# Filler matmuls in the sparse windows and a tighter schedule for the last three batches

A Trainium2 kernel in raw Bass, reviewed for correctness before it was run.

## The reference

~~~python
import numpy as np
import jax
import jax.numpy as jnp
def _softmax(x, axis=-1):
    return jax.nn.softmax(x, axis=axis)
def _gelu(x):
    return jax.nn.gelu(x, approximate=True)
def _silu(x):
    return jax.nn.silu(x)
def _sigmoid(x):
    return jax.nn.sigmoid(x)
def _layernorm(x, axis=-1, eps=1e-05):
    m = jnp.mean(x, axis=axis, keepdims=True)
    v = jnp.var(x, axis=axis, keepdims=True)
    return (x - m) / jnp.sqrt(v + eps)
def _scatter_add(tgt, idx, src, axis=0):
    return tgt.at[idx].add(src)
def _segment_sum(src, seg, n):
    return jax.ops.segment_sum(src, seg, n)
kernel_name = 'mk_macaron_d2_jaxref_r8_d0eea1'
def setup_inputs(seed: int=0):
    np.random.seed(seed)
    _w = jnp.asarray
    def _L0_attn_setup():
        import jax, jax.numpy as jnp
        import numpy as np
        H = 128
        NH = 16
        HD = H // NH
        BETA = 1.0
        STEPS = 2
        EPS_NORM = 1e-12
        EPS_LN = 1e-05
        def _l2norm(x):
            n = jnp.linalg.norm(x, axis=-1, keepdims=True)
            return x / jnp.maximum(n, EPS_NORM)
        key = jax.random.key(seed)
        ks = jax.random.split(key, 10)
        s = 1.0 / np.sqrt(H)
        return {'hidden_states': jax.random.normal(ks[0], (2, 256, H), jnp.float32), 'Wq': jax.random.normal(ks[1], (H, H), jnp.float32) * s, 'bq': jnp.zeros((H,), jnp.float32), 'Wk': jax.random.normal(ks[2], (H, H), jnp.float32) * s, 'bk': jnp.zeros((H,), jnp.float32), 'Wv': jax.random.normal(ks[3], (H, H), jnp.float32) * s, 'bv': jnp.zeros((H,), jnp.float32), 'Wo': jax.random.normal(ks[4], (H, H), jnp.float32) * s, 'bo': jnp.zeros((H,), jnp.float32), 'ln_w': jnp.ones((H,), jnp.float32), 'ln_b': jnp.zeros((H,), jnp.float32)}
    _L0_attn_in = _L0_attn_setup()
    def _L0_ffn_setup():
        import jax, jax.numpy as jnp
        import numpy as np
        key = jax.random.key(seed)
        k1, k2, k3, k4, k5 = jax.random.split(key, 5)
        d_in, d_out, r = (128, 128, 32)
        x = jax.random.normal(k1, (8, 1024, d_in), dtype=jnp.float32)
        W = jax.random.normal(k2, (d_out, d_in), dtype=jnp.float32) * (1.0 / np.sqrt(d_in))
        b = jax.random.normal(k3, (d_out,), dtype=jnp.float32) * 0.01
        V_r = jax.random.normal(k4, (d_in, r), dtype=jnp.float32) * (1.0 / np.sqrt(d_in))
        C = jax.random.normal(k5, (d_out, r), dtype=jnp.float32) * (1.0 / np.sqrt(r))
        return {'x': x, 'W': W, 'b': b, 'V_r': V_r, 'C': C}
    _L0_ffn_in = _L0_ffn_setup()
    def _L1_attn_setup():
        import jax, jax.numpy as jnp
        import numpy as np
        import math
        DIM = 128
        NUM_HEADS = 16
        HEAD_DIM = DIM // NUM_HEADS
        BLOCK_SIZE = 64
        def _block_mask(src_blocks, tgt_blocks, num_blocks):
            i = jnp.arange(num_blocks)[:, None]
            j = jnp.arange(num_blocks)[None, :]
            band = jnp.abs(i - j) <= 1
            glob = (j == 0) | (j == num_blocks - 1)
            bm = band | glob
            bm = bm.at[src_blocks, tgt_blocks].set(True)
            return bm
        key = jax.random.key(seed)
        ks = jax.random.split(key, 12)
        B, S = (2, 256)
        x = jax.random.normal(ks[0], (B, S, DIM), dtype=jnp.float32)
        scale = 0.02
        Wq = jax.random.normal(ks[1], (DIM, DIM), dtype=jnp.float32) * scale
        bq = jnp.zeros((DIM,), dtype=jnp.float32)
        Wk = jax.random.normal(ks[2], (DIM, DIM), dtype=jnp.float32) * scale
        bk = jnp.zeros((DIM,), dtype=jnp.float32)
        Wv = jax.random.normal(ks[3], (DIM, DIM), dtype=jnp.float32) * scale
        bv = jnp.zeros((DIM,), dtype=jnp.float32)
        Wo = jax.random.normal(ks[4], (DIM, DIM), dtype=jnp.float32) * scale
        bo = jnp.zeros((DIM,), dtype=jnp.float32)
        num_blocks = S // BLOCK_SIZE
        src_blocks = jax.random.randint(ks[5], (3,), 0, num_blocks, dtype=jnp.int32)
        tgt_blocks = jax.random.randint(ks[6], (3,), 0, num_blocks, dtype=jnp.int32)
        return {'x': x, 'Wq': Wq, 'bq': bq, 'Wk': Wk, 'bk': bk, 'Wv': Wv, 'bv': bv, 'Wo': Wo, 'bo': bo, 'src_blocks': src_blocks, 'tgt_blocks': tgt_blocks}
    _L1_attn_in = _L1_attn_setup()
    def _L1_ffn_setup():
        import jax, jax.numpy as jnp
        import numpy as np
        DIM = 128
        HIDDEN = 128
        NUM_EXPERTS = 8
        TOP_K = 2
        key = jax.random.key(seed)
        ks = jax.random.split(key, 8)
        std = 0.02
        x = jax.random.normal(ks[0], (2, 128, DIM), dtype=jnp.float32)
        gate_w = jax.random.normal(ks[1], (NUM_EXPERTS, DIM), dtype=jnp.float32) * std
        w1 = jax.random.normal(ks[2], (NUM_EXPERTS, DIM, HIDDEN), dtype=jnp.float32) * std
        w2 = jax.random.normal(ks[3], (NUM_EXPERTS, HIDDEN, DIM), dtype=jnp.float32) * std
        w3 = jax.random.normal(ks[4], (NUM_EXPERTS, DIM, HIDDEN), dtype=jnp.float32) * std
        w1s = jax.random.normal(ks[5], (1, DIM, HIDDEN), dtype=jnp.float32) * std
        w2s = jax.random.normal(ks[6], (1, HIDDEN, DIM), dtype=jnp.float32) * std
        w3s = jax.random.normal(ks[7], (1, DIM, HIDDEN), dtype=jnp.float32) * std
        return {'x': x, 'gate_w': gate_w, 'w1': w1, 'w2': w2, 'w3': w3, 'w1s': w1s, 'w2s': w2s, 'w3s': w3s}
    _L1_ffn_in = _L1_ffn_setup()
    _d = {'L0_attn_hidden_states': _L0_attn_in['hidden_states'], 'L0_attn_Wq': _L0_attn_in['Wq'], 'L0_attn_bq': _L0_attn_in['bq'], 'L0_attn_Wk': _L0_attn_in['Wk'], 'L0_attn_bk': _L0_attn_in['bk'], 'L0_attn_Wv': _L0_attn_in['Wv'], 'L0_attn_bv': _L0_attn_in['bv'], 'L0_attn_Wo': _L0_attn_in['Wo'], 'L0_attn_bo': _L0_attn_in['bo'], 'L0_attn_ln_w': _L0_attn_in['ln_w'], 'L0_attn_ln_b': _L0_attn_in['ln_b'], 'L0_ffn_W': _L0_ffn_in['W'], 'L0_ffn_b': _L0_ffn_in['b'], 'L0_ffn_V_r': _L0_ffn_in['V_r'], 'L0_ffn_C': _L0_ffn_in['C'], 'L1_attn_Wq': _L1_attn_in['Wq'], 'L1_attn_bq': _L1_attn_in['bq'], 'L1_attn_Wk': _L1_attn_in['Wk'], 'L1_attn_bk': _L1_attn_in['bk'], 'L1_attn_Wv': _L1_attn_in['Wv'], 'L1_attn_bv': _L1_attn_in['bv'], 'L1_attn_Wo': _L1_attn_in['Wo'], 'L1_attn_bo': _L1_attn_in['bo'], 'L1_attn_src_blocks': _L1_attn_in['src_blocks'], 'L1_attn_tgt_blocks': _L1_attn_in['tgt_blocks'], 'L1_ffn_gate_w': _L1_ffn_in['gate_w'], 'L1_ffn_w1': _L1_ffn_in['w1'], 'L1_ffn_w2': _L1_ffn_in['w2'], 'L1_ffn_w3': _L1_ffn_in['w3'], 'L1_ffn_w1s': _L1_ffn_in['w1s'], 'L1_ffn_w2s': _L1_ffn_in['w2s'], 'L1_ffn_w3s': _L1_ffn_in['w3s']}
    _x0 = _d['L0_attn_hidden_states']
    _d['L0_attn_hidden_states'] = jax.random.normal(jax.random.fold_in(jax.random.key(seed), 1), (16, 512, 128), dtype=_x0.dtype)
    del _x0
    return _d
def reference(L0_attn_hidden_states, L0_attn_Wq, L0_attn_bq, L0_attn_Wk, L0_attn_bk, L0_attn_Wv, L0_attn_bv, L0_attn_Wo, L0_attn_bo, L0_attn_ln_w, L0_attn_ln_b, L0_ffn_W, L0_ffn_b, L0_ffn_V_r, L0_ffn_C, L1_attn_Wq, L1_attn_bq, L1_attn_Wk, L1_attn_bk, L1_attn_Wv, L1_attn_bv, L1_attn_Wo, L1_attn_bo, L1_attn_src_blocks, L1_attn_tgt_blocks, L1_ffn_gate_w, L1_ffn_w1, L1_ffn_w2, L1_ffn_w3, L1_ffn_w1s, L1_ffn_w2s, L1_ffn_w3s):
    def _L0_attn_ref(hidden_states, Wq, bq, Wk, bk, Wv, bv, Wo, bo, ln_w, ln_b):
        import jax, jax.numpy as jnp
        import numpy as np
        H = 128
        NH = 16
        HD = H // NH
        BETA = 1.0
        STEPS = 2
        EPS_NORM = 1e-12
        EPS_LN = 1e-05
        def _l2norm(x):
            n = jnp.linalg.norm(x, axis=-1, keepdims=True)
            return x / jnp.maximum(n, EPS_NORM)
        B, S, _ = hidden_states.shape
        residual = hidden_states
        mu = jnp.mean(hidden_states, axis=-1, keepdims=True)
        var = jnp.mean(jnp.square(hidden_states - mu), axis=-1, keepdims=True)
        x = (hidden_states - mu) * jax.lax.rsqrt(var + EPS_LN) * ln_w + ln_b
        q = (x @ Wq + bq).reshape(B, S, NH, HD)
        k = (x @ Wk + bk).reshape(B, S, NH, HD)
        v = (x @ Wv + bv).reshape(B, S, NH, HD)
        q = _l2norm(q)
        k = _l2norm(k)
        state = q
        for _ in range(STEPS):
            sim = jnp.einsum('bqhd,bkhd->bqhk', state, k)
            att = jax.nn.softmax(BETA * sim, axis=-1)
            state = jnp.einsum('bqhk,bkhd->bqhd', att, v)
        o = state.reshape(B, S, H) @ Wo + bo
        return residual + o
    def _L0_ffn_ref(x, W, b, V_r, C):
        import jax, jax.numpy as jnp
        import numpy as np
        base = jnp.einsum('bsd,od->bso', x, W) + b
        correction = jnp.einsum('bsr,or->bso', jnp.einsum('bsd,dr->bsr', x, V_r), C)
        return base + correction
    def _L1_attn_ref(x, Wq, bq, Wk, bk, Wv, bv, Wo, bo, src_blocks, tgt_blocks):
        import jax, jax.numpy as jnp
        import numpy as np
        import math
        DIM = 128
        NUM_HEADS = 16
        HEAD_DIM = DIM // NUM_HEADS
        BLOCK_SIZE = 64
        def _block_mask(src_blocks, tgt_blocks, num_blocks):
            i = jnp.arange(num_blocks)[:, None]
            j = jnp.arange(num_blocks)[None, :]
            band = jnp.abs(i - j) <= 1
            glob = (j == 0) | (j == num_blocks - 1)
            bm = band | glob
            bm = bm.at[src_blocks, tgt_blocks].set(True)
            return bm
        B, S, _ = x.shape
        nb = S // BLOCK_SIZE
        q = (x @ Wq.T + bq).reshape(B, NUM_HEADS, S, HEAD_DIM)
        k = (x @ Wk.T + bk).reshape(B, NUM_HEADS, S, HEAD_DIM)
        v = (x @ Wv.T + bv).reshape(B, NUM_HEADS, S, HEAD_DIM)
        bm = _block_mask(src_blocks, tgt_blocks, nb)
        mask = jnp.repeat(jnp.repeat(bm, BLOCK_SIZE, axis=0), BLOCK_SIZE, axis=1)
        scores = jnp.einsum('bhqd,bhkd->bhqk', q, k) / math.sqrt(HEAD_DIM)
        scores = jnp.where(mask[None, None], scores, jnp.float32(-1000000000.0))
        attn = jax.nn.softmax(scores, axis=-1)
        out = jnp.einsum('bhqk,bhkd->bhqd', attn, v)
        out = out.transpose(0, 2, 1, 3).reshape(B, S, DIM)
        return out @ Wo.T + bo
    def _L1_ffn_ref(x, gate_w, w1, w2, w3, w1s, w2s, w3s):
        import jax, jax.numpy as jnp
        import numpy as np
        DIM = 128
        HIDDEN = 128
        NUM_EXPERTS = 8
        TOP_K = 2
        bs, slen, dim = x.shape
        xt = x.reshape(bs * slen, dim)
        logits = xt @ gate_w.T
        scores = jax.nn.softmax(logits.astype(jnp.float32), axis=1).astype(x.dtype)
        top_scores, sel = jax.lax.top_k(scores, TOP_K)
        sel_flat = sel.reshape(-1)
        order = jnp.argsort(sel_flat, stable=True)
        top_scores_sorted = top_scores.reshape(-1)[order]
        token_idx = order // TOP_K
        eid = sel_flat[order]
        routed_in = xt[token_idx] * top_scores_sorted[:, None]
        out_routed = jnp.zeros_like(routed_in)
        for e in range(NUM_EXPERTS):
            m = (eid == e)[:, None]
            xe = jnp.where(m, routed_in, 0.0)
            h = jax.nn.silu(xe @ w1[e]) * (xe @ w3[e])
            out_routed = out_routed + jnp.where(m, h @ w2[e], 0.0)
        hs = jax.nn.silu(xt @ w1s[0]) * (xt @ w3s[0])
        out = hs @ w2s[0]
        out = out.at[token_idx].add(out_routed)
        return out.reshape(bs, slen, dim)
    x = L0_attn_hidden_states
    x = x + 0.5 * _L0_ffn_ref(_layernorm(x, axis=-1), L0_ffn_W, L0_ffn_b, L0_ffn_V_r, L0_ffn_C)
    x = x + _L0_attn_ref(_layernorm(x, axis=-1), L0_attn_Wq, L0_attn_bq, L0_attn_Wk, L0_attn_bk, L0_attn_Wv, L0_attn_bv, L0_attn_Wo, L0_attn_bo, L0_attn_ln_w, L0_attn_ln_b)
    x = x + 0.5 * _L0_ffn_ref(_layernorm(x, axis=-1), L0_ffn_W, L0_ffn_b, L0_ffn_V_r, L0_ffn_C)
    x = x + 0.5 * _L1_ffn_ref(_layernorm(x, axis=-1), L1_ffn_gate_w, L1_ffn_w1, L1_ffn_w2, L1_ffn_w3, L1_ffn_w1s, L1_ffn_w2s, L1_ffn_w3s)
    x = x + _L1_attn_ref(_layernorm(x, axis=-1), L1_attn_Wq, L1_attn_bq, L1_attn_Wk, L1_attn_bk, L1_attn_Wv, L1_attn_bv, L1_attn_Wo, L1_attn_bo, L1_attn_src_blocks, L1_attn_tgt_blocks)
    x = x + 0.5 * _L1_ffn_ref(_layernorm(x, axis=-1), L1_ffn_gate_w, L1_ffn_w1, L1_ffn_w2, L1_ffn_w3, L1_ffn_w1s, L1_ffn_w2s, L1_ffn_w3s)
    return x
_drawn_inputs = setup_inputs
def setup_inputs(seed=0):
    import zlib
    import numpy as np
    out = dict(_drawn_inputs(seed))
    spreads = {'L0_attn_bq': (0.0, 2.0),
     'L0_attn_bk': (0.0, 2.0),
     'L0_attn_bv': (0.0, 0.1),
     'L0_attn_bo': (0.0, 0.1),
     'L0_attn_ln_w': (1.0, 0.6),
     'L0_attn_ln_b': (0.0, 0.1),
     'L1_attn_bq': (0.0, 0.8),
     'L1_attn_bk': (0.0, 0.8),
     'L1_attn_bv': (0.0, 0.8),
     'L1_attn_bo': (0.0, 0.301)}
    factors = {'L0_attn_Wq': 8.0,
     'L0_attn_Wk': 7.419,
     'L0_ffn_b': 8.0,
     'L1_attn_Wq': 8.0,
     'L1_attn_Wk': 8.0,
     'L1_attn_Wv': 8.0,
     'L1_attn_Wo': 8.0,
     'L1_ffn_gate_w': 8.0,
     'L1_ffn_w1': 8.0,
     'L1_ffn_w2': 8.0,
     'L1_ffn_w3': 8.0,
     'L1_ffn_w1s': 8.0,
     'L1_ffn_w2s': 8.0,
     'L1_ffn_w3s': 8.0}
    for name, (base, spread) in spreads.items():
        noise = np.random.default_rng([zlib.crc32(name.encode()), seed]).standard_normal(out[name].shape)
        drawn = base * np.exp(spread * noise) if base else spread * noise
        out[name] = jnp.asarray(drawn.astype(out[name].dtype))
    for name, factor in factors.items():
        out[name] = (out[name] * factor).astype(out[name].dtype)
    return out
~~~

## The kernel before

This version passed the check below.

Parts that the change does not touch are left out, as marked.

~~~python
from contextlib import ExitStack
import numpy as np
import concourse.bass as bass
from concourse import mybir
F32 = mybir.dt.float32
F32R = mybir.dt.float32r
I32 = mybir.dt.int32
U32 = mybir.dt.uint32
ALU = mybir.AluOpType
ACT = mybir.ActivationFunctionType
AX_X = mybir.AxisListType.X
P = 128
NB = 16
S = 512
TC = S // P
NH = 16
HD = P // NH
NG = 4
ROWS = 32
NE = 8
EX = NE + 1
HALF = S // 2
MASK_BLOCK = 64
NJ = S // MASK_BLOCK
TOKENS_OF_BLOCK = MASK_BLOCK // NH
EPS = 1e-5
RSQRT_GUESS = float(0x5F3759DF)
ADD0 = 3 * HD
VW = HD + 1
NX = 5
QUADS = 3
B_ST = 0
B_SM = 2
B_UT = 4
B_SIDE, SIDES = 5, 3
WIN = 8
TURN = 12 * WIN
SM_AT = (0, 1, 2, 3, 5, 6, 8, 9)
JOB = 10
UNIT = 1.75
S1_AT = (0, 8, 24, 40)
S2_AT = (48, 64, 80, 88)
S2_MAX_AT = (31, 42, 63, 73)
L1_AT = (16, 32, 56, 72)
L1_MAX_AT = (0, 10, 21, 52)
SIDE_EVENTS = frozenset("ffn_xt ffn_y p0_xt p0_qkv p0_op turn state rows o_t o_y m_xt m_logits m_gt m_gu m_down "
                        "p1_xt p1_qkv p1_op".split())
HOP = 0.8
LAG = {
    "act": {n: HOP for n in "st ffn_xt p0_xt p1_xt o_t m_xt p0_op p1_op state m_gt m_gu".split()},
    "dve": {**{n: HOP for n in "sm ffn_y p0_qkv p1_qkv turn rows o_y m_logits m_down m_probs".split()},
            "m_gu": 2 * HOP},
    "pool": {**{n: HOP for n in "ffn_stats p0_stats p1_stats m_stats p0_sums p0_hi p1_hi m_index".split()},
             "turn": 2 * HOP},
    "sp": {"m_gt": 2 * HOP, "p1_values": HOP},
    "pe": {},
}
class Timeline:
    def __init__(self):
        self.marks = []
    def at(self, pos, name, *args):
        self.marks.append((pos, len(self.marks), name, args))
    def close(self):
        self.no, self.use, count, numbered = {}, {}, {}, []
        ends, uses, moved = [-1e9] * SIDES, [0] * SIDES, {}
        marks = sorted(self.marks, key=lambda m: m[:2], reverse=True)
        def put_back(mark):
            at = len(marks)
            while at and marks[at - 1][:2] < mark[:2]:
                at -= 1
            marks.insert(at, mark)
        while marks:
            pos, i, name, args = marks.pop()
            key = (name,) + args
            if name in SIDE_EVENTS:
                half = moved.get(key[:-1]) if name == "m_down" and args[-1] else None
                if half is not None:
                    bank, first = half
                    if pos < first + 0.7:
                        put_back((first + 0.7, i, name, args))
                        continue
                else:
                    bank = min(range(SIDES), key=lambda k: ends[k])
                    if pos < ends[bank] + 0.15:
                        put_back((ends[bank] + 0.15, i, name, args))
                        continue
                    self.use[key] = bank, uses[bank]
                    uses[bank] += 1
                    if name == "m_down":
                        moved[key[:-1]] = bank, pos
                ends[bank] = pos + (1e6 if name == "m_down" and half is None else 0) + \
                    max(LAG[e].get(name, 0) for e in ("act", "dve"))
            n = count[name] = count.get(name, -1) + 1
            self.no[key] = n
            numbered.append((pos, i, name, args, n))
        self.order = {e: sorted(numbered, key=lambda m: (m[0] + lag.get(m[2], 0), m[1])) for e, lag in LAG.items()}
        return self
def window(t, start, kind, b, g):
    for i in range(WIN):
        t.at(start + i, "st", kind, b, g, i)
    for kc in range(TC):
        t.at(start + 2 * kc + 3.3, "pv", kind, b, g, kc)
    t.at(start + 10.2, "uts", kind, b, g)
    t.at(start + 11.2, "turn", kind, b, g)
    if kind == "S1":
        t.at(start + 14.2, "state", b, g)
def max_job(t, start, kind, b, g):
    seen = [0, 0]
    for slot in SM_AT:
        half = (start + slot + 1) % 2
        t.at(start + slot + 0.01, "sm", kind, b, g, half, seen[half])
        seen[half] += 1
    t.at(start + JOB + 0.6, "mx", kind, b, g)
    t.at(start + JOB + 1.2, "rows", kind, b, g)
def ffn_events(t, start, b, k):
    t.at(start, "ffn_stats", b, k)
    t.at(start + 1.4, "ffn_xt", b, k)
    t.at(start + 2.4, "ffn_bias", b, k)
    t.at(start + 4.2, "ffn_y", b, k)
def moe_events(t, start, units, b, k):
    t.at(start, "m_stats", b, k)
    t.at(start + 1.4, "m_xt", b, k)
    t.at(start + 3.8, "m_logits", b, k)
    t.at(start + 5.2, "m_probs", b, k)
    t.at(start + 7, "m_index", b, k)
    t.at(start + 9.2, "m_gt", b, k)
    for e in range(EX):
        t.at(units + 2 * UNIT * e - 2, "m_xe", b, k, e)
        for h in range(2):
            t.at(units + UNIT * (2 * e + h) + 0.5, "m_gu", b, k, e, h)
    for tc in range(TC):
        for part in range(2):
            t.at(units + 2 * UNIT * EX + 1.4 + 2 * tc + part, "m_down", b, k, tc, part)
def moe_length():
    return 2 * UNIT * EX + 10
def timeline():
    t = Timeline()
    for b in range(NB):
        t0 = b * TURN
        t.at(t0 - 60, "load", b)
        ffn_events(t, t0 - 37, b, 0)
        p = t0 - 30.5
        t.at(p, "p0_stats", b)
        t.at(p + 1.4, "p0_xt", b)
        t.at(p + 4, "p0_res", b)
        for tc in range(TC):
            t.at(p + 4.6 + tc, "p0_qkv", b, tc)
        t.at(p + 9.4, "p0_squares", b)
        t.at(p + 11.5, "p0_sums", b)
        for i in range(2):
            t.at(p + 17 + i, "p0_hi", b, i)
        for g, at in enumerate((-11, -9, -5, 2)):
            for i in range(2):
                t.at(t0 + at + i + 0.4, "p0_op", b, g, i)
        for g in range(NG):
            window(t, t0 + S1_AT[g], "S1", b, g)
            window(t, t0 + S2_AT[g], "S2", b, g)
            max_job(t, t0 + S2_MAX_AT[g], "S2", b, g)
            window(t, t0 + 2 * TURN + L1_AT[g], "L1", b, g)
            max_job(t, t0 + 2 * TURN + L1_MAX_AT[g], "L1", b, g)
        o = t0 + TURN + 5
        t.at(o + 0.4, "o_t", b, 0)
        t.at(o + 1.9, "o_y", b, 0)
        ffn_events(t, o + 3.2, b, 1)
        moe_events(t, o + 8.5, t0 + TURN + 30, b, 0)
        p = t0 + TURN + 72
        t.at(p, "p1_stats", b)
        t.at(p + 1.4, "p1_xt", b)
        t.at(p + 2.4, "p1_res", b)
        for tc in range(TC):
            t.at(p + 4.2 + tc, "p1_qkv", b, tc)
        t.at(p + 8, "p1_values", b)
        for i in range(2):
            t.at(p + 8.2 + i, "p1_hi", b, i)
            for n in range(TC):
                t.at(p + 11.4 + 4 * i + n, "p1_op", b, n, i)
        o = t0 + 2 * TURN + 85
        t.at(o + 0.4, "o_t", b, 1)
        t.at(o + 1.9, "o_y", b, 1)
        if b < NB - 2:
            units = t0 + 3 * TURN + 72
            moe_events(t, t0 + 3 * TURN + 54, units, b, 1)
        else:
            units = o + (17 if b == NB - 1 else 27)
            moe_events(t, o + 3.2, units, b, 1)
        t.at(units + moe_length(), "store", b)
    return t.close()
def signals(nc, ctx, names):
    return {n: ctx.enter_context(nc.semaphore(n)) for n in names.split()}
def build(nc, x, ffn_wT, ffn_vT, ffn_cT, ffn_b, wqkv0, bqkv0, wo0, bo0, lnw, lnb,
          wqkv1, bqkv1, wo1, bo1, src, tgt, gateT, w13, w2, ident, consts, out):
    line = timeline()
    order, no, use = line.order, line.no, line.use
    with ExitStack() as ctx:
        def sb(name, shape, dt=F32):
            return ctx.enter_context(nc.sbuf_tensor(name, shape, dt))
        ps = ctx.enter_context(nc.psum_tensor("ps", [P, 8, 512], F32))
        gates_dram = [nc.dram_tensor(f"gates_dram{i}", [EX * S], F32).ap() for i in range(2)]
        id_sb = sb("id_sb", [P, P])
        con = sb("con", [P, 25])
        weff = sb("weff", [P, P])
        wqkv = [sb(f"wqkv_{i}", [P, 3 * P]) for i in range(2)]
        bqkv = [sb(f"bqkv_{i}", [P, 3 * P]) for i in range(2)]
        wo = [sb(f"wo_{i}", [P, P]) for i in range(2)]
        bo = [sb(f"bo_{i}", [P, P]) for i in range(2)]
        bffn = sb("bffn", [P, P])
        gate_w = sb("gate_w", [P, NE])
        w13_sb = sb("w13_sb", [P, EX, 2, P])
        w2_sb = sb("w2_sb", [P, EX, P])
        maskb = sb("maskb", [P, NJ])
        X = [sb(f"X{i}", [P, TC, P]) for i in range(NX)]
        xT_a = sb("xT_a", [P, S])
        xT_b = sb("xT_b", [P, S])
        xT_m = [sb(f"xT_m{i}", [P, S]) for i in range(2)]
        O = [sb(f"O{i}", [P, TC, P]) for i in range(2)]
        OT = xT_b
        stack0 = [sb(f"stack0{n}", [P, TC * NH, ROWS]) for n in "kq"]
        stack1 = [sb(f"stack1{n}", [P, NH * TC, ROWS]) for n in "kq"]
        qstack = sb("qstack", [P, TC * NG, ROWS])
# ... lines 220 to 236 left out
        G = sb("G", [P, EX * S])
        gT = sb("gT", [EX, S])
        xe = [sb(f"xe{i}", [P, S]) for i in range(2)]
        th = [sb(f"th{i}", [P, HALF]) for i in range(2)]
        hid = sb("hid", [P, EX, S])
        lg = sb("lg", [P, TC, NE])
        lmax = sb("lmax", [P, TC])
# ... lines 244 to 248 left out
        pick = [sb(f"pick{i}", [P, TC, NE]) for i in range(2)]
        gate = sb("gate", [P, TC, EX])
        loaded = ctx.enter_context(nc.semaphore("loaded"))
        zeroed = ctx.enter_context(nc.semaphore("zeroed"))
        prep = ctx.enter_context(nc.semaphore("prep"))
        weff_psum = ctx.enter_context(nc.semaphore("weff_psum"))
        folded = ctx.enter_context(nc.semaphore("folded"))
# ... lines 256 to 262 left out
        hit = pr[:, 0:3, :]
        w13_flat = w13_sb[:].rearrange("p e k d -> p (e k d)")
        loads = [
            (id_sb[:], ident), (con[:], consts), (weff[:], ffn_wT), (vT, ffn_vT), (cT, ffn_cT),
            (wqkv[0][:], wqkv0), (wqkv[1][:], wqkv1), (wo[0][:], wo0), (wo[1][:], wo1),
            (lnw_sb, lnw), (lnb_sb, lnb), (gate_w[:], gateT), (w13_flat, w13), (w2_sb[:], w2),
# ... lines 269 to 273 left out
        with nc.Block() as setup:
# ... lines 275 to 280 left out
            def _(pool):
# ... lines 282 to 288 left out
                for t in ones:
                    nc.gpsimd.memset(t, 1.0).then_inc(zeroed, 1)
            @setup.tensor
            def _(pe):
                pe.wait_ge(loaded, 16 * len(loads))
                nc.tensor.matmul(ps[:, 0, 0:P], vT, cT, start=True, stop=True).then_inc(weff_psum, 1)
                pe.wait_ge(prep, 5)
                nc.tensor.matmul(ps[:, 1, 0:P], cmat, weff[:], start=True, stop=True)
                nc.tensor.matmul(ps[:, 1, P:P + NE], cmat, gate_w[:], start=True, stop=True)
                nc.tensor.matmul(ps[:, 1, HALF:S], cmat, w13_flat[:, 4 * S:4 * S + HALF], start=True, stop=True)
# ... lines 299 to 305 left out
            def _(dve):
# ... lines 307 to 323 left out
                for r in range(3):
# ... lines 325 to 328 left out
                    link(nc.vector.tensor_scalar(hit[:, r, :], hit[:, r, :], pairs_f[:, 0, r:r + 1], None, ALU.mult))
                    link(nc.vector.tensor_tensor(maskb[:], con[:, 0:NJ] if r == 0 else maskb[:], hit[:, r, :],
                                                 ALU.max))
                link(nc.vector.tensor_scalar(maskb[:], maskb[:], -1.0, 1e9, ALU.add, ALU.mult))
                for tile, row in zip(stack1, (con[:, NJ:2 * NJ], maskb[:])):
# ... lines 334 to 341 left out
                for i in range(4):
                    link(nc.vector.tensor_copy(w13_flat[:, i * S:(i + 1) * S], ps[:, 4 + i, :]))
                link(nc.vector.tensor_copy(w13_flat[:, 4 * S:4 * S + HALF], ps[:, 1, HALF:S]))
        x_loaded = [ctx.enter_context(nc.semaphore(f"x_loaded{i}")) for i in range(2)]
        stored = [ctx.enter_context(nc.semaphore(f"stored{i}")) for i in range(2)]
        side_full = [ctx.enter_context(nc.semaphore(f"side_full{i}")) for i in range(SIDES)]
        side_read = [ctx.enter_context(nc.semaphore(f"side_read{i}")) for i in range(SIDES)]
        gates_in = [ctx.enter_context(nc.semaphore(f"gates_in{i}")) for i in range(3)]
        sem = signals(nc, ctx, "dve_step pool_step "
# ... lines 351 to 354 left out
                               "p1_var p1_r p1_res p1_hi p1_lo v_moved "
                               "m_var m_r m_shifted m_exped m_indexed m_gated gates_out m_xe m_tanh")
        o_part = (sem["o0_part"], sem["o1_part"])
        x_dram = x.rearrange("b (c p) d -> b p c d", p=P)
# ... lines 359 to 377 left out
        def layer(kind):
            return 1 if kind == "L1" else 0
        def values_of(kind, b):
            return v_sb[layer(kind)][b % 2]
# ... lines 382 to 385 left out
        def moe_x_ready(b, k):
            if k == 0:
                return sem["ffn_done"], no[("ffn_y", b, 1)] + 1
            return sem["o_added"], no[("o_y", b, 1)] + 1
        gu_of = {no[key]: key for key in use if key[0] == "m_gu"}
        def play(engine, steps):
            for _, _, name, args, n in order[engine]:
                if name in steps:
                    steps[name](n, *args)
        block = ctx.enter_context(nc.Block())
        @block.sync
        def _(sp):
            def load(n, b):
                if b >= NX:
                    sp.wait_ge(stored[(b - NX) % 2], 16 * ((b - NX) // 2 + 1))
                sp.dma_start(tok(b)[:], x_dram[b]).then_inc(x_loaded[b % 2], 16)
            def m_gt(n, b, k):
                sp.wait_ge(*read(("m_gt", b, k)))
                sp.dma_start(gates_dram[n % 2].rearrange("(e s) -> e s", e=EX), gT[:]).then_inc(sem["gates_out"], 16)
                sp.wait_ge(sem["gates_out"], 16 * (n + 1))
                if n:
                    sp.wait_ge(sem["m_xe"], EX * n)
                for c in range(3):
                    cols = slice(c * 3 * S, (c + 1) * 3 * S)
                    sp.dma_start(G[:, cols], gates_dram[n % 2][cols].partition_broadcast(P)).then_inc(gates_in[c], 16)
            def p1_values(n, b):
                sp.wait_ge(*read(("p1_qkv", b, TC - 1)))
                v = v_sb[1][b % 2][:, 0:TC * NH * VW].rearrange("p (k g x) -> p k g x", k=TC, g=NG)
                source = v_tok[:].rearrange("p (k q) c e -> p k q (c e)", q=NG)
                for g in range(NG):
                    for q in range(NG):
                        sp.dma_start(v[ROWS * q:ROWS * (q + 1), :, g, :],
                                     source[ROWS * g:ROWS * (g + 1), :, q, :]).then_inc(sem["v_moved"], 16)
            def store(n, b):
                sp.wait_ge(*read(("m_down", b, 1, TC - 1, 0)))
                sp.dma_start(out_dram[b], tok(b)[:]).then_inc(stored[b % 2], 16)
            play("sp", dict(load=load, m_gt=m_gt, p1_values=p1_values, store=store))
            for i in range(2):
                sp.wait_ge(stored[i], 16 * (NB // 2))
        @block.tensor
        def _(pe):
            def take_side(key):
                if use[key][1]:
                    pe.wait_ge(side_read[use[key][0]], use[key][1])
                return side_bank(key)
            def turn_chunks(key, blocks):
                bank = take_side(key)
                for i, t in enumerate(blocks):
                    ins = nc.tensor.transpose(bank[:, i * P:(i + 1) * P], t, id_sb[:])
                ins.then_inc(full_signal(key), 1)
            def project(key, xT, weight, width):
                bank = take_side(key)
                for tc in range(TC):
                    ins = nc.tensor.matmul(bank[:, tc * width:(tc + 1) * width], xT[:, tc * P:(tc + 1) * P], weight,
                                           start=True, stop=True)
                ins.then_inc(full_signal(key), 1)
            def token_chunks(b):
                return [tok(b)[:, tc, :] for tc in range(TC)]
            def ffn_xt(n, b, k):
                pe.wait_ge(*x_ready(b, k))
                turn_chunks(("ffn_xt", b, k), token_chunks(b))
            def ffn_y(n, b, k):
                pe.wait_ge(*read(("ffn_xt", b, k)))
                project(("ffn_y", b, k), xT_a, weff[:], P)
            def p0_xt(n, b):
                pe.wait_ge(sem["ffn_done"], no[("ffn_y", b, 0)] + 1)
                turn_chunks(("p0_xt", b), token_chunks(b))
            def p1_xt(n, b):
                pe.wait_ge(*read(("m_down", b, 0, TC - 1, 0)))
                turn_chunks(("p1_xt", b), token_chunks(b))
            def qkv(key, xT, a, tc):
                bank = take_side(key)
                nc.tensor.matmul(bank[:, 0:3 * P], xT[:, tc * P:(tc + 1) * P], wqkv[a][:],
                                 start=True, stop=True).then_inc(full_signal(key), 1)
            def p0_qkv(n, b, tc):
                pe.wait_ge(*read(("p0_xt", b)))
                qkv(("p0_qkv", b, tc), xT_a, 0, tc)
            def p1_qkv(n, b, tc):
                pe.wait_ge(*read(("p1_xt", b)))
                qkv(("p1_qkv", b, tc), xT_b, 1, tc)
            def p0_op(n, b, g, i):
                pe.wait_ge(sem["p0_lo"], 2 * b + i + 1)
                turn_chunks(("p0_op", b, g, i),
                            [stack0[i][:, tc * NH + NG * g:tc * NH + NG * (g + 1), :] for tc in range(TC)])
            def p1_op(n, b, c, i):
                pe.wait_ge(sem["p1_lo"], 2 * b + i + 1)
                turn_chunks(("p1_op", b, c, i), [stack1[i][:, TC * h:TC * (h + 1), :] for h in range(NG * c, NG * c + NG)])
            def st(n, kind, b, g, i):
                a = layer(kind)
                if i == 0 and kind == "S1":
                    pe.wait_ge(*read(("p0_op", b, g, 1)))
                elif i == 0:
                    pe.wait_ge(sem["rows_added"], job_no(kind, b, g) + 1)
                if n:
                    pe.wait_ge(sem["exp_done"], n)
                for h in range(2):
                    j, kc = 2 * (i % 2) + h, i // 2
                    rows = slice(ROWS * j, ROWS * (j + 1))
                    nc.tensor.matmul(ps[:, B_ST + h, :],
                                     kT[a][rows, g * S + kc * P:g * S + (kc + 1) * P], qT[a][rows, g * S:(g + 1) * S],
                                     start=True, stop=True).then_inc(sem["st_ready"], 1)
            def pv(n, kind, b, g, kc):
                w = window_no(kind, b, g)
                v = values_of(kind, b)
                if kc == 0:
                    if kind == "S1":
                        pe.wait_ge(*read(("p0_qkv", b, TC - 1)))
                    if kind == "L1":
                        pe.wait_ge(sem["v_moved"], 16 * 16 * (b + 1))
                    if w:
                        pe.wait_ge(sem["ut_copied"], w)
                pe.wait_ge(sem["exp_done"], 2 * (n + 1))
                for j in range(NG):
                    at = (kc * NH + NG * g + j) * VW
                    ins = nc.tensor.matmul(ps[ROWS * j:ROWS * (j + 1), B_UT, :], v[:, at:at + ROWS],
                                           probs[:, n % QUADS, j, :], start=(kc == 0), stop=(kc == TC - 1))
                ins.then_inc(sem["pv_done"], 1)
            def turn(n, kind, b, g):
                pe.wait_ge(sem["ut_copied"], n + 1)
                turn_chunks(("turn", kind, b, g), [uts[:, tc * P:(tc + 1) * P] for tc in range(TC)])
            def state(n, b, g):
                pe.wait_ge(sem["state_lo"], n + 1)
                turn_chunks(("state", b, g), [qstack[:, NG * tc:NG * (tc + 1), :] for tc in range(TC)])
            def sm(n, kind, b, g, half, tc):
                a = layer(kind)
                if n % (2 * TC) == 0 and a == 0:
                    pe.wait_ge(*read(("state", b, g)))
                elif n % (2 * TC) == 0:
                    pe.wait_ge(*read(("p1_op", b, TC - 1, 0)))
                    pe.wait_ge(*read(("p1_op", b, TC - 1, 1)))
                if n:
                    pe.wait_ge(sem["sm_read"], n)
                for h in range(2):
                    j = 2 * half + h
                    rows = slice(ROWS * j, ROWS * (j + 1))
                    nc.tensor.matmul(ps[:, B_SM + h, :], qT[a][rows, g * S + tc * P:g * S + (tc + 1) * P],
                                     kT[a][rows, g * S:(g + 1) * S], start=True, stop=True).then_inc(sem["sm_ready"], 1)
            def rows(n, kind, b, g):
                pe.wait_ge(sem["mx_ready"], n + 1)
# ... lines 525 to 530 left out
                project(("o_y", b, a), OT, wo[a][:], P)
            def m_xt(n, b, k):
                pe.wait_ge(*moe_x_ready(b, k))
                turn_chunks(("m_xt", b, k), token_chunks(b))
            def m_logits(n, b, k):
                pe.wait_ge(*read(("m_xt", b, k)))
                project(("m_logits", b, k), xT_m[n % 2], gate_w[:], NE)
            def m_gt(n, b, k):
                pe.wait_ge(sem["m_gated"], n + 1)
                bank = take_side(("m_gt", b, k))
                for tc in range(TC):
                    ins = nc.tensor.transpose(bank[0:EX, tc * P:(tc + 1) * P], gate[:, tc, :], id_sb[:])
                ins.then_inc(full_signal(("m_gt", b, k)), 1)
            def m_gu(n, b, k, e, h):
                run, key = run_no(b, k), ("m_gu", b, k, e, h)
                if h == 0:
                    pe.wait_ge(sem["m_xe"], EX * run + e + 1)
                bank = take_side(key)
                source = xe[(EX * run + e) % 2][:, HALF * h:HALF * (h + 1)]
                for i in range(2):
                    ins = nc.tensor.matmul(bank[:, HALF * i:HALF * (i + 1)], w13_sb[:, e, i, :], source,
                                           start=True, stop=True)
                ins.then_inc(full_signal(key), 1)
            def m_down(n, b, k, tc, part):
                key = ("m_down", b, k, tc, 0)
                if part == 0:
                    pe.wait_ge(*read(("m_gu", b, k, NE, tc // 2)))
                    take_side(key)
                for e in ((0, 1, 2, 3, 4), (5, 6, 7, 8))[part]:
                    ins = nc.tensor.matmul(side_bank(key)[:, 0:P], hid[:, e, tc * P:(tc + 1) * P], w2_sb[:, e, :],
                                           start=(e == 0), stop=(e == EX - 1))
                if part == 1:
                    ins.then_inc(full_signal(key), 1)
            play("pe", dict(ffn_xt=ffn_xt, ffn_y=ffn_y, p0_xt=p0_xt, p0_qkv=p0_qkv, p0_op=p0_op, st=st, pv=pv, turn=turn,
                      state=state, sm=sm, rows=rows, o_t=o_t, o_y=o_y, m_xt=m_xt, m_logits=m_logits, m_gt=m_gt,
                      m_gu=m_gu, m_down=m_down, p1_xt=p1_xt, p1_qkv=p1_qkv, p1_op=p1_op))
        @block.scalar
        def _(act):
            def copy_out(key, dst):
                act.wait_ge(*filled(key))
                nc.scalar.activation(dst, side_bank(key), ACT.Copy).then_inc(read_signal(key), 1)
            def ffn_xt(n, b, k):
                copy_out(("ffn_xt", b, k), xT_a[:])
            def p0_xt(n, b):
                copy_out(("p0_xt", b), xT_a[:])
            def p1_xt(n, b):
                copy_out(("p1_xt", b), xT_b[:])
            def o_t(n, b, a):
                copy_out(("o_t", b, a), OT[:])
            def m_xt(n, b, k):
                if n >= 2:
                    act.wait_ge(sem["m_xe"], EX * (n - 1))
                copy_out(("m_xt", b, k), xT_m[n % 2][:])
            def p0_op(n, b, g, i):
                copy_out(("p0_op", b, g, i), (kT, qT)[i][0][:, g * S:(g + 1) * S])
            def p1_op(n, b, c, i):
                key = ("p1_op", b, c, i)
                dst = (kT, qT)[i][1][:].rearrange("p (g c t) -> p c g t", g=NG, c=NH)[:, NG * c:NG * (c + 1), :, :]
                act.wait_ge(*filled(key))
                nc.scalar.activation(dst, side_bank(key).rearrange("p (c g t) -> p c g t", c=NG, g=NG),
                                     ACT.Copy).then_inc(read_signal(key), 1)
            def st(n, kind, b, g, i):
                quad = n // 2
                if n % 2 == 0 and quad >= QUADS:
                    act.wait_ge(sem["pv_done"], quad - QUADS + 1)
                j = 2 * (n % 2)
                act.wait_ge(sem["st_ready"], 2 * (n + 1))
                nc.scalar.activation(probs[:, quad % QUADS, j:j + 2, :], ps[:, B_ST:B_ST + 2, :],
                                     ACT.Exp).then_inc(sem["exp_done"], 1)
            def uts_copy(n, kind, b, g):
                act.wait_ge(sem["pv_done"], TC * (n + 1))
                dst, source = uts[:], ps[:, B_UT, :]
                if kind == "L1":
                    dst = dst.rearrange("p (t c) -> p c t", c=NH)
                    source = source.rearrange("p (c t) -> p c t", c=NH)
# ... lines 606 to 611 left out
            def m_gt(n, b, k):
                key = ("m_gt", b, k)
                act.wait_ge(*filled(key))
                if n:
                    act.wait_ge(sem["gates_out"], 16 * n)
                nc.scalar.activation(gT[:], side_bank(key)[0:EX, :], ACT.Copy).then_inc(read_signal(key), 1)
            def m_gu(n, b, k, e, h):
                key = ("m_gu", b, k, e, h)
                act.wait_ge(*filled(key))
                if n >= 2:
                    act.wait_ge(*read(gu_of[n - 2]))
                nc.scalar.activation(th[n % 2][:], side_bank(key)[:, 0:HALF], ACT.Tanh,
                                     scale=0.5).then_inc(sem["m_tanh"], 1)
            play("act", dict(ffn_xt=ffn_xt, p0_xt=p0_xt, p1_xt=p1_xt, o_t=o_t, m_xt=m_xt, p0_op=p0_op, p1_op=p1_op, st=st,
                      uts=uts_copy, state=state, m_probs=m_probs, m_gt=m_gt, m_gu=m_gu))
        @block.vector
        def _(dve):
# ... lines 629 to 646 left out
            def ffn_stats(n, b, k):
                dve.wait_ge(*x_ready(b, k))
                norm_input(b, f_mv, f_n, sem["ffn_var"])
            def ffn_y(n, b, k):
                key = ("ffn_y", b, k)
                dve.wait_ge(sem["ffn_r"], n + 1)
                dve.wait_ge(sem["ffn_biased"], n + 1)
                dve.wait_ge(*filled(key))
                for tc in range(TC):
# ... lines 656 to 658 left out
                    if tc < TC - 1:
                        continue
                    ins.then_inc(read_signal(key), 1)
                dve.wait_ge(*read(key))
                dve.sem_inc(sem["ffn_done"], 1)
            def p0_stats(n, b):
                dve.wait_ge(sem["ffn_done"], no[("ffn_y", b, 0)] + 1)
                moments(b, p0_mv)
                nc.vector.tensor_scalar(p0_n[:, 0, 0:TC], p0_mv[:, :, 1], EPS, None, ALU.add)
# ... lines 668 to 670 left out
            def qkv(key, a, tc, r, v_dst):
                dve.wait_ge(*filled(key))
                bank = side_bank(key)
                nc.vector.scalar_tensor_tensor(out=qk[a][:, tc, :], in0=bank[:, 0:2 * P], scalar=r,
                                               in1=bqkv[a][:, 0:2 * P], op0=ALU.mult, op1=ALU.add)
                nc.vector.scalar_tensor_tensor(out=v_dst, in0=bank[:, 2 * P:3 * P].rearrange("p (h d) -> p h d", d=HD),
                                               scalar=r, in1=bqkv[a][:, 2 * P:3 * P].rearrange("p (h d) -> p h d", d=HD),
                                               op0=ALU.mult, op1=ALU.add).then_inc(read_signal(key), 1)
            def p0_qkv(n, b, tc):
                if tc == 0:
                    dve.wait_ge(sem["p0_r"], b + 1)
# ... lines 682 to 700 left out
            def p1_stats(n, b):
                dve.wait_ge(*read(("m_down", b, 0, TC - 1, 0)))
                norm_input(b, p1_mv, p1_n, sem["p1_var"])
            def p1_qkv(n, b, tc):
                if tc == 0:
                    dve.wait_ge(sem["p1_r"], b + 1)
# ... lines 707 to 709 left out
            def p1_hi(n, b, i):
                if i == 0:
                    dve.wait_ge(*read(("p1_qkv", b, TC - 1)))
                nc.vector.tensor_copy(heads1(i)[:, :, :, 0:HD].bitcast(F32R), source_of(1, i)).then_inc(sem["p1_hi"], 1)
            def turn(n, kind, b, g):
                key = ("turn", kind, b, g)
                bank = side_bank(key).rearrange("p (x e) -> p x e", e=ROWS)
# ... lines 717 to 719 left out
                if kind == "S1":
                    nc.vector.tensor_tensor(st8[:], bank[:, :, 0:HD], inv, ALU.mult).then_inc(read_signal(key), 1)
                    dve.wait_ge(*read(key))
                    nc.vector.tensor_copy(qstack[:, :, 0:HD].bitcast(F32R), st8[:]).then_inc(sem["state_hi"], 1)
# ... lines 724 to 732 left out
            def sm(n, kind, b, g, half, tc):
                dve.wait_ge(sem["sm_ready"], 2 * (n + 1))
                nc.vector.tensor_reduce(negmax[job_no(kind, b, g) % 2][:, tc, 2 * half:2 * half + 2],
                                        ps[:, B_SM:B_SM + 2, :], AX_X, ALU.max, negate=True).then_inc(sem["sm_read"], 1)
            def mx_fill(n, kind, b, g):
                dve.wait_ge(sem["sm_read"], 2 * TC * (n + 1))
# ... lines 739 to 775 left out
            def m_index(n, b, k):
# ... lines 777 to 787 left out
                ins.then_inc(sem["m_indexed"], 1)
            def m_gu(n, b, k, e, h):
                key = ("m_gu", b, k, e, h)
                dve.wait_ge(sem["m_tanh"], n + 1)
                link(nc.vector.scalar_tensor_tensor(out=th[n % 2][:], in0=th[n % 2][:], scalar=1.0,
                                                    in1=side_bank(key)[:, 0:HALF], op0=ALU.add, op1=ALU.mult))
                nc.vector.tensor_tensor(hid[:, e, HALF * h:HALF * (h + 1)], side_bank(key)[:, HALF:S], th[n % 2][:],
                                        ALU.mult).then_inc(read_signal(key), 1)
            def m_down(n, b, k, tc, part):
                if part == 0:
                    return
# ... lines 799 to 806 left out
        def _(pool):
# ... lines 808 to 829 left out
            def ffn_bias(n, b, k):
                pool.wait_ge(*filled(("ffn_xt", b, k)))
                nc.gpsimd.tensor_tensor(tok(b)[:], tok(b)[:], wide(bffn), ALU.add).then_inc(sem["ffn_biased"], 1)
            def p0_stats(n, b):
                pool.wait_ge(sem["p0_var"], b + 1)
                newton(p0_n).then_inc(sem["p0_r"], 1)
            def p0_res(n, b):
                pool.wait_ge(sem["p0_r"], b + 1)
                pool.wait_ge(*filled(("p0_xt", b)))
                nc.gpsimd.tensor_tensor(p0_m[:, 0, :], p0_mv[:, :, 0], p0_n[:, 1, 0:TC], ALU.mult)
                link(nc.gpsimd.tensor_scalar(p0_m[:, 1, :], p0_n[:, 1, 0:TC], 1.0, None, ALU.add))
# ... lines 841 to 850 left out
            def p0_squares(n, b):
                pool.wait_ge(*read(("p0_qkv", b, TC - 1)))
                for i in range(2):
                    ins = nc.gpsimd.tensor_tensor(heads0(0)[:, :, :, HD * i:HD * (i + 1)], qk_heads(0, i), qk_heads(0, i),
# ... lines 855 to 875 left out
            def p1_res(n, b):
                pool.wait_ge(*filled(("p1_xt", b)))
                nc.gpsimd.tensor_tensor(tok(b)[:], tok(b)[:], wide(bo[1]), ALU.add).then_inc(sem["p1_res"], 1)
            def p1_hi(n, b, i):
                pool.wait_ge(sem["p1_hi"], n + 1)
                low_parts(heads1(i), qk_heads(1, i), i, sem["p1_lo"])
            def turn(n, kind, b, g):
                if kind == "S1":
                    m = no[("state", b, g)]
# ... lines 885 to 891 left out
            def m_index(n, b, k):
# ... lines 893 to 897 left out
                nc.gpsimd.tensor_tensor(gate[:, :, 0:NE], pick[0][:], r.to_broadcast([P, TC, NE]),
                                        ALU.mult).then_inc(sem["m_gated"], 1)
            def m_xe(n, b, k, e):
                run = run_no(b, k)
                if e == 0:
# ... lines 903 to 907 left out
                nc.gpsimd.tensor_tensor(xe[n % 2][:], xT_m[run % 2][:], G[:, e * S:(e + 1) * S],
                                        ALU.mult).then_inc(sem["m_xe"], 1)
            play("pool", dict(ffn_stats=ffn_stats, ffn_bias=ffn_bias, p0_stats=p0_stats, p0_res=p0_res, p0_squares=p0_squares,
                      p0_sums=p0_sums, p0_hi=p0_hi, p1_stats=p1_stats, p1_res=p1_res, p1_hi=p1_hi, turn=turn,
                      m_stats=m_stats, m_index=m_index, m_xe=m_xe))
def kernel(**inputs):
# ... lines 914 to 925 left out
    consts = np.concatenate([static, own[:, None] == blocks, np.tile(blocks, (P, 1)), own[:, None]], 1)
# ... lines 927 to 942 left out
    args = {k: nc.dram_tensor(f"in_{k}", v.shape, mybir.dt.from_np(v.dtype), kind="ExternalInput").ap()
            for k, v in arrays.items()}
    shape = arrays["x"].shape
    args["out"] = nc.dram_tensor("out_0", shape, F32, kind="ExternalOutput").ap()
# ... lines 947 to 950 left out
~~~

## The change

The change aims to shorten the two ends of the pipelined run. In windows where the tensor engine has little work, it issues extra matmuls into whichever side bank is free, so that the array clock stays up. For batches 13 to 15 it replaces the steady-state offsets with hand-placed positions and a shorter MoE unit, because no later batch competes for the engines there. The existing timeline allocator still gives out side banks and orders every engine's list.

~~~diff
--- before.py
+++ after.py
@@ -42,10 +42,18 @@
 S2_AT = (48, 64, 80, 88)
 S2_MAX_AT = (31, 42, 63, 73)
 L1_AT = (16, 32, 56, 72)
 L1_MAX_AT = (0, 10, 21, 52)
+LAST = (NB - 1) * TURN
+L1_END = {NB - 2: tuple(LAST + TURN + i for i in (10, 20, 30, 40)), NB - 1: tuple(LAST + TURN + i for i in (90, 100, 110, 120))}
+L1_MAX_END = 14
+UNIT_END = 1.1
+OUT1_END = {NB - 2: LAST + TURN + 52, NB - 1: LAST + TURN + 132}
+MOE0_END = LAST + TURN + 24
+P1_END = LAST + TURN + 55
+MOE1_END = {NB - 3: LAST + TURN + 54, NB - 2: LAST + TURN + 84, NB - 1: LAST + TURN + 149}
 SIDE_EVENTS = frozenset("ffn_xt ffn_y p0_xt p0_qkv p0_op turn state rows o_t o_y m_xt m_logits m_gt m_gu m_down "
-                        "p1_xt p1_qkv p1_op".split())
+                        "p1_xt p1_qkv p1_op warm".split())
 HOP = 0.8
 LAG = {
     "act": {n: HOP for n in "st ffn_xt p0_xt p1_xt o_t m_xt p0_op p1_op state m_gt m_gu".split()},
     "dve": {**{n: HOP for n in "sm ffn_y p0_qkv p1_qkv turn rows o_y m_logits m_down m_probs".split()},
@@ -84,8 +92,12 @@
                     if pos < ends[bank] + 0.15:
                         put_back((ends[bank] + 0.15, i, name, args))
                         continue
                     self.use[key] = bank, uses[bank]
+                    if name == "warm":
+                        ends[bank] = pos + 0.3
+                        numbered.append((pos, i, name, args, count.setdefault(name, 0)))
+                        continue
                     uses[bank] += 1
                     if name == "m_down":
                         moved[key[:-1]] = bank, pos
                 ends[bank] = pos + (1e6 if name == "m_down" and half is None else 0) + \
@@ -97,8 +109,10 @@
         return self
 def window(t, start, kind, b, g):
     for i in range(WIN):
         t.at(start + i, "st", kind, b, g, i)
+        if b == 0 and kind != "L1" or b == 1 and kind == "S1" or b == NB - 1 and kind == "L1":
+            t.at(start + i + 0.5, "warm", kind, b, g, i)
     for kc in range(TC):
         t.at(start + 2 * kc + 3.3, "pv", kind, b, g, kc)
     t.at(start + 10.2, "uts", kind, b, g)
     t.at(start + 11.2, "turn", kind, b, g)
@@ -116,24 +130,23 @@
     t.at(start, "ffn_stats", b, k)
     t.at(start + 1.4, "ffn_xt", b, k)
     t.at(start + 2.4, "ffn_bias", b, k)
     t.at(start + 4.2, "ffn_y", b, k)
-def moe_events(t, start, units, b, k):
+def moe_events(t, start, units, unit, b, k):
     t.at(start, "m_stats", b, k)
     t.at(start + 1.4, "m_xt", b, k)
     t.at(start + 3.8, "m_logits", b, k)
     t.at(start + 5.2, "m_probs", b, k)
     t.at(start + 7, "m_index", b, k)
     t.at(start + 9.2, "m_gt", b, k)
     for e in range(EX):
-        t.at(units + 2 * UNIT * e - 2, "m_xe", b, k, e)
+        t.at(units + 2 * unit * e - 2, "m_xe", b, k, e)
         for h in range(2):
-            t.at(units + UNIT * (2 * e + h) + 0.5, "m_gu", b, k, e, h)
+            t.at(units + unit * (2 * e + h) + 0.5, "m_gu", b, k, e, h)
     for tc in range(TC):
         for part in range(2):
-            t.at(units + 2 * UNIT * EX + 1.4 + 2 * tc + part, "m_down", b, k, tc, part)
-def moe_length():
-    return 2 * UNIT * EX + 10
+            t.at(units + 2 * unit * EX + 1.4 + 2 * tc + part, "m_down", b, k, tc, part)
+    return units + 2 * unit * EX + 10
 def timeline():
     t = Timeline()
     for b in range(NB):
         t0 = b * TURN
@@ -155,16 +168,21 @@
         for g in range(NG):
             window(t, t0 + S1_AT[g], "S1", b, g)
             window(t, t0 + S2_AT[g], "S2", b, g)
             max_job(t, t0 + S2_MAX_AT[g], "S2", b, g)
-            window(t, t0 + 2 * TURN + L1_AT[g], "L1", b, g)
-            max_job(t, t0 + 2 * TURN + L1_MAX_AT[g], "L1", b, g)
+            at = L1_END[b][g] if b in L1_END else t0 + 2 * TURN + L1_AT[g]
+            window(t, at, "L1", b, g)
+            max_job(t, at - L1_MAX_END if b in L1_END else t0 + 2 * TURN + L1_MAX_AT[g], "L1", b, g)
         o = t0 + TURN + 5
         t.at(o + 0.4, "o_t", b, 0)
         t.at(o + 1.9, "o_y", b, 0)
         ffn_events(t, o + 3.2, b, 1)
-        moe_events(t, o + 8.5, t0 + TURN + 30, b, 0)
         p = t0 + TURN + 72
+        if b < NB - 1:
+            moe_events(t, o + 8.5, t0 + TURN + 30, UNIT, b, 0)
+        else:
+            moe_events(t, o + 8.5, MOE0_END, UNIT_END, b, 0)
+            p = P1_END
         t.at(p, "p1_stats", b)
         t.at(p + 1.4, "p1_xt", b)
         t.at(p + 2.4, "p1_res", b)
         for tc in range(TC):
@@ -173,18 +191,17 @@
         for i in range(2):
             t.at(p + 8.2 + i, "p1_hi", b, i)
             for n in range(TC):
                 t.at(p + 11.4 + 4 * i + n, "p1_op", b, n, i)
-        o = t0 + 2 * TURN + 85
+        o = OUT1_END.get(b, t0 + 2 * TURN + 85)
         t.at(o + 0.4, "o_t", b, 1)
         t.at(o + 1.9, "o_y", b, 1)
-        if b < NB - 2:
-            units = t0 + 3 * TURN + 72
-            moe_events(t, t0 + 3 * TURN + 54, units, b, 1)
+        if b < NB - 3:
+            end = moe_events(t, t0 + 3 * TURN + 54, t0 + 3 * TURN + 72, UNIT, b, 1)
         else:
-            units = o + (17 if b == NB - 1 else 27)
-            moe_events(t, o + 3.2, units, b, 1)
-        t.at(units + moe_length(), "store", b)
+            units = MOE1_END[b]
+            end = moe_events(t, max(o + 3.2, units - 16), units, UNIT_END, b, 1)
+        t.at(end, "store", b)
     return t.close()
 def signals(nc, ctx, names):
     return {n: ctx.enter_context(nc.semaphore(n)) for n in names.split()}
 def build(nc, x, ffn_wT, ffn_vT, ffn_cT, ffn_b, wqkv0, bqkv0, wo0, bo0, lnw, lnb,
@@ -427,8 +444,11 @@
             def take_side(key):
                 if use[key][1]:
                     pe.wait_ge(side_read[use[key][0]], use[key][1])
                 return side_bank(key)
+            def warm(n, kind, b, g, i):
+                nc.tensor.matmul(take_side(("warm", kind, b, g, i))[:, 0:HALF], id_sb[:], w13_sb[:, 0, :, :],
+                                 start=True, stop=True)
             def turn_chunks(key, blocks):
                 bank = take_side(key)
                 for i, t in enumerate(blocks):
                     ins = nc.tensor.transpose(bank[:, i * P:(i + 1) * P], t, id_sb[:])
@@ -560,9 +580,9 @@
                     ins = nc.tensor.matmul(side_bank(key)[:, 0:P], hid[:, e, tc * P:(tc + 1) * P], w2_sb[:, e, :],
                                            start=(e == 0), stop=(e == EX - 1))
                 if part == 1:
                     ins.then_inc(full_signal(key), 1)
-            play("pe", dict(ffn_xt=ffn_xt, ffn_y=ffn_y, p0_xt=p0_xt, p0_qkv=p0_qkv, p0_op=p0_op, st=st, pv=pv, turn=turn,
+            play("pe", dict(warm=warm, ffn_xt=ffn_xt, ffn_y=ffn_y, p0_xt=p0_xt, p0_qkv=p0_qkv, p0_op=p0_op, st=st, pv=pv, turn=turn,
                       state=state, sm=sm, rows=rows, o_t=o_t, o_y=o_y, m_xt=m_xt, m_logits=m_logits, m_gt=m_gt,
                       m_gu=m_gu, m_down=m_down, p1_xt=p1_xt, p1_qkv=p1_qkv, p1_op=p1_op))
         @block.scalar
         def _(act):
~~~

## The check

The check is the build for the chip, then a run in the instruction-level simulator with its race detector on. The run must end, and the outputs must be finite and agree with the reference within bounds. The ways it can end:

A. it passes
B. a data race: two accesses to the same memory (SBUF, PSUM or DRAM) that nothing orders, a PSUM bank conflict among them
C. a semaphore race: a wait that different increments can meet, or an increment or clear that is not ordered with a wait and can change what the wait sees
D. deadlock or hang: instructions wait on each other for ever, whether the build finds the cycle, the simulator stops, or the run times out
E. NaN or inf turns up in an output or on the way
F. wrong values: finite, but they differ from the reference by more than the check allows
G. a read of memory that was never written or still holds another tile's data, or an access out of bounds
H. the build refuses the kernel: no space, an operand or instruction that the hardware rules do not allow, or a check of the builder such as low-precision accumulation
I. the chip stops the program with an error

## The review, before the run

**Filler and the side banks.** `warm` writes a side bank that no engine reads. It goes through `take_side`, which waits `side_read[bank] >= uses[bank]`, so every earlier real use has been read. In `close` the warm branch stores `use[key]` and continues before `uses[bank] += 1`. The filler signals neither `side_full` nor `side_read`, so the counts still match real uses. The next real use waits for the same value and follows on the same engine. The Trainium skill's PSUM page says PE writes land in issue order, so this overwrite is ordered.

**Filler and accumulation.** `start=True` would clear a group's bits if a bank were shared with an open `m_down`. That bank's end is raised by 1e6 between its two parts, so the allocator cannot choose it. The B_ST, B_SM and B_UT banks are not touched.

**Filler operands.** `id_sb[:]` is [128,128]. `w13_sb[:, 0, :, :]` is [128,2,128], 256 columns against `[:, 0:HALF]`, which is also 256. Both operands are F32, filled in setup and never written later. The moving operand is 3-D against a 2-D output. Existing transposes already take 3-D data into 2-D outputs, so a refusal is unlikely.

**Deadlock through reordering.** Each engine plays in position order, and side events can be pushed later. The danger is a pushed event overtaking its consumer on the same engine. Tight places, worked out:
- Opening, `ffn_y` of batch 0 at 108.4: DVE plays it at 109.2, before `m_stats` at 109.5. Nearby are the turn at 107.2 and fillers at 107.5 and 108.5. One bank is free, so there is no delay.
- `o_y` at 102.9 against `ffn_stats` at 104.2: a bank is free, so there is no delay.
- Batch 14 `p1_op` ends at 1530.4. The first `sm` is now at 1532.01, and the bank replay shows no push.
- Batch 15 `p1_qkv` 3 at 1598.2, DVE 1599.0, against `p1_hi` at 1599.2. `m_gu` now arrives every 1.1 and holds a bank for 1.75. Bank ends before the two arrivals at 1598.2 are 1597.6, 1598.0 and 1598.7, so both fit without delay.
- Batch 15 `p1_op` with batch 13 `m_gu` and batch 14 `m_xt`/`m_logits`: the last `p1_op` slips from 1609.4 to about 1609.7, before `sm` at 1612.01.
- Rows come 2.8 before their window, for example 1543.2 against 1546. None of the L1 rows pushes is near that.
- Last turn 1587.2 against `o_t` 1588.4, and 1667.2 against 1668.4: banks are free.
- Batch 15 first MoE: `m_xe` at 1558 precedes `m_gt` at 1558.7. On pool, `m_index` is at 1557.3, before `m_xe`. The gate path needs nothing later from pool.

**Single buffers in the tail.**
- `hid`: the last `m_down` is at 1588.2, 1618.2 and 1648.2; the next run's first `m_gu` is at 1590.5, 1620.5 and 1685.5.
- `kT[1]`/`qT[1]`: batch 14's last `st` is at 1583, and batch 15's `p1_op` starts at 1602.4. PE order and `filled` order the overwrite.
- `xT_b`, aliased as `OT`: `o_y` at 1589.9 precedes `p1_xt` at 1592.4 on PE.
- `G`: sp still waits `sem["m_xe"] >= EX * n`.
- `xT_m`: `act.wait_ge(sem["m_xe"], EX * (n - 1))` still protects it.
- `xe` and `th`: `m_gu` order survives, because delays stay below 1.1.

**Counts.** MoE runs keep the order 14/0, 12/1, 15/0, 13/1, 14/1, 15/1, and their `m_xe` ranges do not overlap, so `EX * run + e` holds. Max jobs are 10 apart, and their eight `sm` do not interleave. Even starts give four of each half. `mx` at +10.6 precedes the next job's DVE `sm` at +10.81. Windows 10 apart are looser than the existing spacing of 8. The store count is still 16.

**Branches.** `b < NB - 3` leaves 13, 14 and 15, all keys of `MOE1_END`. `OUT1_END.get` covers 13.

**Numerics.** No arithmetic that reaches the output changes.

**Least trusted:** the tail from 1590 to 1612, where 1.1-spaced `m_gu` share three banks with batch 15's `p1` events and a margin of 0.2 guards `p1_hi`.

A 0.88, B 0.03, C 0.01, D 0.04, E 0.003, F 0.01, G 0.005, H 0.02, I 0.002

Forecast: A

## The result

The version passed the check. It also gave the right result on a Trainium2 chip.

## An earlier try

An earlier version of this change deadlocked:

~~~text
DeadlockException: Deadlock detected!
simulate(): machine quiescent with 27 timeline(s) still parked — deadlock:
  core 0 I-20902: parked on SemWait { wait: SyncWait { sync_type: semaphore, id: 114, ant_name: Some("side_read2"), wait_mode: sem_ge_imm, wait_value: Some(562), wait_reg: None }, receive_overhead_ns: 12 }
  core 0 I-28941: parked on SemWait { wait: SyncWait { sync_type: semaphore, id: 111, ant_name: Some("side_full2"), wait_mode: sem_ge_imm, wait_value: Some(561), wait_reg: None }, receive_overhead_ns: 4 }
  core 0 I-38481: parked on SemWait { wait: SyncWait { sync_type: semaphore, id: 124, ant_name: Some("sm_ready"), wait_mode: sem_ge_imm, wait_value: Some(1922), wait_reg: None }, receive_overhead_ns: 7 }
  core 0 I-38483: parked on DeviceAcquire { device: Engine { engine: DVE, component: WAIT_STAGE }, role: OTHER, parts: DeviceParts { mask: 65535, mode: 0 } }
  core 0 I-38485: parked on DeviceAcquire { device: Engine { engine: DVE, component: WAIT_STAGE }, role: OTHER, parts: DeviceParts { mask: 65535, mode: 0 } }
  core 0 I-38487: parked on DeviceAcquire { device: Engine { engine: DVE, component: WAIT_STAGE }, role: OTHER, parts: DeviceParts { mask: 65535, mode: 0 } }
[cut]
~~~

From that version to this one:

~~~diff
--- before.py
+++ after.py
@@ -38,25 +38,25 @@
 SM_AT = (0, 1, 2, 3, 5, 6, 8, 9)
 JOB = 10
 UNIT = 1.75
 S1_AT = (0, 8, 24, 40)
 S2_AT = (48, 64, 80, 88)
 S2_MAX_AT = (31, 42, 63, 73)
 L1_AT = (16, 32, 56, 72)
 L1_MAX_AT = (0, 10, 21, 52)
 LAST = (NB - 1) * TURN
-L1_END = {NB - 2: tuple(LAST + TURN + i for i in (6, 16, 26, 36)), NB - 1: tuple(LAST + TURN + i for i in (86, 96, 106, 116))}
+L1_END = {NB - 2: tuple(LAST + TURN + i for i in (10, 20, 30, 40)), NB - 1: tuple(LAST + TURN + i for i in (90, 100, 110, 120))}
 L1_MAX_END = 14
 UNIT_END = 1.1
-OUT1_END = {NB - 2: LAST + TURN + 48, NB - 1: LAST + TURN + 128}
+OUT1_END = {NB - 2: LAST + TURN + 52, NB - 1: LAST + TURN + 132}
 MOE0_END = LAST + TURN + 24
 P1_END = LAST + TURN + 55
-MOE1_END = {NB - 3: LAST + TURN + 47, NB - 2: LAST + TURN + 76, NB - 1: LAST + TURN + 144}
+MOE1_END = {NB - 3: LAST + TURN + 54, NB - 2: LAST + TURN + 84, NB - 1: LAST + TURN + 149}
 SIDE_EVENTS = frozenset("ffn_xt ffn_y p0_xt p0_qkv p0_op turn state rows o_t o_y m_xt m_logits m_gt m_gu m_down "
                         "p1_xt p1_qkv p1_op warm".split())
 HOP = 0.8
 LAG = {
     "act": {n: HOP for n in "st ffn_xt p0_xt p1_xt o_t m_xt p0_op p1_op state m_gt m_gu".split()},
     "dve": {**{n: HOP for n in "sm ffn_y p0_qkv p1_qkv turn rows o_y m_logits m_down m_probs".split()},
             "m_gu": 2 * HOP},
     "pool": {**{n: HOP for n in "ffn_stats p0_stats p1_stats m_stats p0_sums p0_hi p1_hi m_index".split()},
              "turn": 2 * HOP},
~~~

## Which parts matter

Each of these was run through the same check:

- the change without its part at lines 88 to 101 (from `uses[bank] += 1`) of the kernel before: passed the check
- the change without its part at lines 431 to 564 (from `def turn_chunks(key, blocks):`) of the kernel before: passed the check

## Why

**The tail and the earlier try.** Correctness here rests on each engine's play order. In `sm`, PE first waits `read(("p1_op", b, TC - 1, 0))` and `read(("p1_op", b, TC - 1, 1))`. PE itself issues those transposes, so they must come earlier in PE's list.

`LAST + TURN` is 1536. Batch 14's `p1` starts at 1344 + 96 + 72 = 1512, so its last `p1_op` stands at 1512 + 11.4 + 7 = 1530.4. With `L1_MAX_END = 14`, the earlier try put batch 14's first L1 max job at 1542 − 14, and its first `sm` at 1528.01. By printed positions the first wait's last `p1_op` stands at 1526.4, ahead of it, but the second wait came before the transposes it waits for, on one in-order stream. The present values put that `sm` at 1532.01.

The dump agrees. DVE waits `sm_ready` 1922 = 2(n + 1), so n = 960 and the job is 960 / 8 = 120. Before it come 64 S2 jobs and 14 × 4 = 56 L1 jobs, so job 120 is batch 14's first L1 job. PE is held at `side_read2` 562, while another waiter needs `side_full2` 561, which only PE's side-bank instructions raise. In PE's code order the waiting `sm` stands before that fill, so PE waits for work that needs its own later instruction. The dump does not name the engine of the `side_read2` wait and the body of `read` is not printed, so placing that wait on PE and matching the value 562 to one particular key are inferences.

Batch 15 had the same inversion: `sm` at 1608.01 against a last `p1_op` at 1609.4. It now stands at 1612.01. That second inversion was never reached in the earlier run.

**`hid`.** Batch 15's first MoE ends its `m_down` at 1560 + 19.8 + 8.4 = 1588.2. The next MoE run now issues its first `m_gu` at 1590.5, so PE has issued every read of `hid` before the tanh chain lets DVE rewrite it. By printed positions the earlier `MOE1_END` put that `m_gu` at 1583.5, inside the `m_down` sequence. DVE's `m_gu` has no printed wait for the old readers: it waits `m_tanh`, so PE order is the protection. Whether the earlier overlap would have raced is not run, because the deadlock came first.

**Filler.** `warm` goes through `take_side`, so it overwrites a bank only after every earlier real use has been read. The next real use is a later PE instruction, either a transpose or a matmul group opened with `start=True`, and it overwrites the filler where it writes. In `close` the branch stores `use[key]` and continues before `uses[bank] += 1`. The filler raises neither side semaphore, so the counts stay true. Had it been counted as a use, the next `take_side` on that bank would wait for a read that no engine performs (not run). Without `take_side` it could overwrite a bank still being read (not run). An open `m_down` is safe because its bank's end is raised by 1e6 until the second part.

**Runs with a part left out.** Without the part covering the `warm` branch in `close` and the filler marks in `window`, the kernel passed. Without the part covering the `warm` function and its entry in `play`, it passed too. So neither the filler instructions nor the places they take in the bank allocation are needed for correctness, and the retimed tail holds without them.

**Not settled.** No run moved one tail constant alone. The smallest working shift, the 0.2 margin before `p1_hi`, and which of the retimed constants were needed are all unknown.

## On a chip

The right result on a Trainium2 chip is reported, so correctness in that run is not open. The simulator pass does not show whether the filler keeps the array clock up: the Trainium skill's page on TensorE and its clock gate says the gate follows recent activity in a free-running window. No timing is shown.

## The review in hindsight

The forecast was right. The step that decided it was comparing producer and consumer positions on the same engine: "Batch 14 `p1_op` ends at 1530.4. The first `sm` is now at 1532.01". That is the very pair that the earlier try had reversed, with `sm` at 1528.01. The review also placed batch 15's last `p1_op` before `sm` at 1612.01, and `hid`'s last `m_down` at 1588.2 before 1590.5.

Its account of the filler, with `take_side` and no increment of `uses`, agrees with the pass of the full version; the two runs that left the filler out do not test its `take_side`.

One real weakness is that "the bank replay shows no push" gives no worked bank ends for batch 14, although that pair has a margin of only about 1.6. The least trust went to 1590–1612, on account of bank pushes. The constraint that had actually failed was `sm` after `p1_op`, and for batch 14 it lies before that range.

## What to carry to other kernels

When a static schedule orders each engine's instructions by position, moving a constant can put a wait ahead of the instruction on the same engine that leads to its signal. For every moved event, list what it waits for and compare the positions, counting pushes by the bank allocator. Do the same for a single buffer that is protected only by an engine's order. Filler work that borrows a shared bank and that nothing reads should wait like a real user but leave the use counts alone; check too that no accumulation group is open in that bank.
